# Moving the residual split of the second table pack from the Vector engine to TensorE matmuls with ScalarE copies, and the ScalarE start-up order around it

A Trainium2 kernel in raw Bass, reviewed for correctness before it was run.

## The reference

~~~python
import numpy as np
import jax
import jax.numpy as jnp
def _softmax(x, axis=-1):
    return jax.nn.softmax(x, axis=axis)
def _gelu(x):
    return jax.nn.gelu(x, approximate=True)
def _silu(x):
    return jax.nn.silu(x)
def _sigmoid(x):
    return jax.nn.sigmoid(x)
def _layernorm(x, axis=-1, eps=1e-05):
    m = jnp.mean(x, axis=axis, keepdims=True)
    v = jnp.var(x, axis=axis, keepdims=True)
    return (x - m) / jnp.sqrt(v + eps)
def _scatter_add(tgt, idx, src, axis=0):
    return tgt.at[idx].add(src)
def _segment_sum(src, seg, n):
    return jax.ops.segment_sum(src, seg, n)
kernel_name = 'mk_dlrm_tower_d1_rec_r8_2d8ee4'
def setup_inputs(seed: int=0):
    np.random.seed(seed)
    _w = jnp.asarray
    def _rec_inputs():
        import jax
        import jax.numpy as jnp
        _tk = jax.random.key(seed)
        dense_ctx = jax.random.normal(jax.random.fold_in(_tk, 190), (2048, 16), jnp.float32)
        ids = jnp.stack([jax.random.randint(jax.random.fold_in(_tk, 200 + f), (2048,), 0, v, jnp.int32) for f, v in enumerate([12500, 1250, 1250, 125000, 1000, 1250, 12500, 1000, 12500, 125000, 1000, 12500, 1250, 1000, 125000, 1000])], axis=1)
        tbl_0 = 0.05 * jax.random.normal(jax.random.fold_in(_tk, 500 + 0), (12500, 16), jnp.float32)
        tbl_1 = 0.05 * jax.random.normal(jax.random.fold_in(_tk, 500 + 1), (1250, 16), jnp.float32)
        tbl_2 = 0.05 * jax.random.normal(jax.random.fold_in(_tk, 500 + 2), (1250, 16), jnp.float32)
        tbl_3 = 0.05 * jax.random.normal(jax.random.fold_in(_tk, 500 + 3), (125000, 16), jnp.float32)
        tbl_4 = 0.05 * jax.random.normal(jax.random.fold_in(_tk, 500 + 4), (1000, 16), jnp.float32)
        tbl_5 = 0.05 * jax.random.normal(jax.random.fold_in(_tk, 500 + 5), (1250, 16), jnp.float32)
        tbl_6 = 0.05 * jax.random.normal(jax.random.fold_in(_tk, 500 + 6), (12500, 16), jnp.float32)
        tbl_7 = 0.05 * jax.random.normal(jax.random.fold_in(_tk, 500 + 7), (1000, 16), jnp.float32)
        tbl_8 = 0.05 * jax.random.normal(jax.random.fold_in(_tk, 500 + 8), (12500, 16), jnp.float32)
        tbl_9 = 0.05 * jax.random.normal(jax.random.fold_in(_tk, 500 + 9), (125000, 16), jnp.float32)
        tbl_10 = 0.05 * jax.random.normal(jax.random.fold_in(_tk, 500 + 10), (1000, 16), jnp.float32)
        tbl_11 = 0.05 * jax.random.normal(jax.random.fold_in(_tk, 500 + 11), (12500, 16), jnp.float32)
        tbl_12 = 0.05 * jax.random.normal(jax.random.fold_in(_tk, 500 + 12), (1250, 16), jnp.float32)
        tbl_13 = 0.05 * jax.random.normal(jax.random.fold_in(_tk, 500 + 13), (1000, 16), jnp.float32)
        tbl_14 = 0.05 * jax.random.normal(jax.random.fold_in(_tk, 500 + 14), (125000, 16), jnp.float32)
        tbl_15 = 0.05 * jax.random.normal(jax.random.fold_in(_tk, 500 + 15), (1000, 16), jnp.float32)
        _rk = jax.random.fold_in(_tk, 7)
        r_x0 = -0.000233584 + 0.999828 * jax.random.normal(jax.random.fold_in(_rk, 101), (2048, 39, 16), jnp.float32)
        W_top1 = 0.0606339 * jax.random.normal(jax.random.fold_in(_tk, 801), (272, 512), jnp.float32)
        W_top2 = 0.0441942 * jax.random.normal(jax.random.fold_in(_tk, 802), (512, 256), jnp.float32)
        W_top3 = 0.0625 * jax.random.normal(jax.random.fold_in(_tk, 803), (256, 1), jnp.float32)
        b_top1 = jnp.zeros((512,), jnp.float32)
        b_top2 = jnp.zeros((256,), jnp.float32)
        return (dense_ctx, ids, tbl_0, tbl_1, tbl_2, tbl_3, tbl_4, tbl_5, tbl_6, tbl_7, tbl_8, tbl_9, tbl_10, tbl_11, tbl_12, tbl_13, tbl_14, tbl_15, r_x0, W_top1, b_top1, W_top2, b_top2, W_top3)
    dense_ctx, ids, tbl_0, tbl_1, tbl_2, tbl_3, tbl_4, tbl_5, tbl_6, tbl_7, tbl_8, tbl_9, tbl_10, tbl_11, tbl_12, tbl_13, tbl_14, tbl_15, r_x0, W_top1, b_top1, W_top2, b_top2, W_top3 = _rec_inputs()
    def _L0_rec_setup():
        import jax, jax.numpy as jnp
        import numpy as np
        B, S, F, D, K = (1024, 16, 39, 16, 16)
        key = jax.random.key(seed)
        k1, k2, k3, k4, k5 = jax.random.split(key, 5)
        xl = jax.random.normal(k1, (B, S, D), dtype=jnp.float32)
        x0 = jax.random.normal(k2, (B, F, D), dtype=jnp.float32)
        w = jnp.broadcast_to(jnp.eye(D, dtype=jnp.float32), (K, D, D)) + 0.02 * jax.random.normal(k3, (K, D, D), dtype=jnp.float32)
        alpha = jnp.ones((S * F, K), dtype=jnp.float32) + 0.02 * jax.random.normal(k4, (S * F, K), dtype=jnp.float32)
        hv = jnp.ones((K, D, 1), dtype=jnp.float32) + 0.02 * jax.random.normal(k5, (K, D, 1), dtype=jnp.float32)
        return {'xl': xl, 'x0': x0, 'w': w, 'alpha': alpha, 'hv': hv}
    _L0_rec_all = _L0_rec_setup()
    _L0_rec_in = {k: v for k, v in _L0_rec_all.items() if k in ('w', 'alpha', 'hv')}
    del _L0_rec_all
    return {'dense_ctx': dense_ctx, 'ids': ids, 'tbl_0': tbl_0, 'tbl_1': tbl_1, 'tbl_2': tbl_2, 'tbl_3': tbl_3, 'tbl_4': tbl_4, 'tbl_5': tbl_5, 'tbl_6': tbl_6, 'tbl_7': tbl_7, 'tbl_8': tbl_8, 'tbl_9': tbl_9, 'tbl_10': tbl_10, 'tbl_11': tbl_11, 'tbl_12': tbl_12, 'tbl_13': tbl_13, 'tbl_14': tbl_14, 'tbl_15': tbl_15, 'r_x0': r_x0, 'W_top1': W_top1, 'b_top1': b_top1, 'W_top2': W_top2, 'b_top2': b_top2, 'W_top3': W_top3, 'L0_rec_w': _L0_rec_in['w'], 'L0_rec_alpha': _L0_rec_in['alpha'], 'L0_rec_hv': _L0_rec_in['hv']}
def reference(dense_ctx, ids, tbl_0, tbl_1, tbl_2, tbl_3, tbl_4, tbl_5, tbl_6, tbl_7, tbl_8, tbl_9, tbl_10, tbl_11, tbl_12, tbl_13, tbl_14, tbl_15, r_x0, W_top1, b_top1, W_top2, b_top2, W_top3, L0_rec_w, L0_rec_alpha, L0_rec_hv):
    import jax
    import jax.numpy as jnp
    def _L0_rec_ref(xl, x0, w, alpha, hv):
        import jax, jax.numpy as jnp
        import numpy as np
        B, S, F, D, K = (1024, 16, 39, 16, 16)
        b, s, d = xl.shape
        f = x0.shape[1]
        A = jnp.repeat(x0, s, axis=1)
        Bm = jnp.repeat(xl, f, axis=2).reshape(b, s * f, d)
        out = jnp.einsum('bnh,bnd,nk,khd,kd->bkh', A, Bm, alpha, w, hv[..., 0])
        return out
    e = jnp.stack([tbl_0[ids[:, 0]], tbl_1[ids[:, 1]], tbl_2[ids[:, 2]], tbl_3[ids[:, 3]], tbl_4[ids[:, 4]], tbl_5[ids[:, 5]], tbl_6[ids[:, 6]], tbl_7[ids[:, 7]], tbl_8[ids[:, 8]], tbl_9[ids[:, 9]], tbl_10[ids[:, 10]], tbl_11[ids[:, 11]], tbl_12[ids[:, 12]], tbl_13[ids[:, 13]], tbl_14[ids[:, 14]], tbl_15[ids[:, 15]]], axis=1)
    z = _L0_rec_ref(e, r_x0, L0_rec_w, L0_rec_alpha, L0_rec_hv)
    z = z.reshape(z.shape[0], -1)
    h = jnp.concatenate([z, dense_ctx], axis=1)
    h = jnp.maximum(h @ W_top1 + b_top1, 0.0)
    h = jnp.maximum(h @ W_top2 + b_top2, 0.0)
    y = h @ W_top3
    return y
_drawn_inputs = setup_inputs
def setup_inputs(seed=0):
    import zlib
    import numpy as np
    out = dict(_drawn_inputs(seed))
    spreads = {'b_top1': (0.0, 0.1), 'b_top2': (0.0, 0.1)}
    factors = {}
    for name, (base, spread) in spreads.items():
        noise = np.random.default_rng([zlib.crc32(name.encode()), seed]).standard_normal(out[name].shape)
        drawn = base * np.exp(spread * noise) if base else spread * noise
        out[name] = jnp.asarray(drawn.astype(out[name].dtype))
    for name, factor in factors.items():
        out[name] = (out[name] * factor).astype(out[name].dtype)
    return out
~~~

## The kernel before

This version passed the check below.

Parts that the change does not touch are left out, as marked.

~~~python
from contextlib import ExitStack
import concourse.bass as bass
from concourse import mybir
B, F, S, D, K = 2048, 39, 16, 16, 16
P = 128
HB = 256
NH = B // HB
CH = 2 * HB
NCH = B // CH
UNITS = 2 * ((F + 7) // 8)
BT = CH // P
NT = B // P
FT = (F + 7) // 8
HP = D // 2
QH = HP // 2
CW = 8
ZW = 2 * K
H1, H2 = 512, 256
VOCAB = [12500, 1250, 1250, 125000, 1000, 1250, 12500, 1000, 12500, 125000, 1000, 12500, 1250, 1000, 125000, 1000]
TP = 125
HOT = [4, 1, 2, 5, 12, 7, 10, 13, 15]
N_FIRST = 4
KT = {f: VOCAB[f] // TP for f in HOT}
KT_AT = {f: sum(KT[g] for g in HOT[:n]) for n, f in enumerate(HOT)}
KT_ALL = sum(KT.values())
PACKS = [HOT[:N_FIRST], HOT[N_FIRST:]]
TABLE_LOADS = [[(0, 112), (112, TP)], [(0, TP)]]
PACK_K = [sum(KT[f] for f in pack) for pack in PACKS]
G = 2
GROUP = {f: KT[f] // G for f in HOT}
KINDS = [[4, 7, 10, 13, 15], [1, 2, 5, 12]]
PLACES = [GROUP[fs[0]] for fs in KINDS]
OF_KIND = slice(HOT.index(KINDS[1][0]), HOT.index(KINDS[1][-1]) + 1)
assert HOT[OF_KIND] == KINDS[1] and all(GROUP[f] == PLACES[kind] for kind in range(2) for f in KINDS[kind])
MASK_ORDER = KINDS[0] + KINDS[1]
MASK_AT = {f: sum(GROUP[g] for g in MASK_ORDER[:n]) for n, f in enumerate(MASK_ORDER)}
N_MASK = sum(GROUP.values())
N_PLACES = max(PLACES)
SIZES = [(0, len(HOT), -G), (0, len(HOT), -1)]
ROUND = float(3 << 22)
# ... lines 41 to 49 left out
FRONT_FILLS = [[[1, 2], [4]], [[5]], [[7, 10, 13]], [[12], [15]]]
HALF_FILLS = [[[4, 7, 10, 13]], [[15], [1, 2]], [[5, 12]]]
FILLS = [(_n, _runs) for _n in range(8) for _runs in (FRONT_FILLS if _n == 0 else HALF_FILLS)]
FIRST_FILLS = {_n: 0 if _n == 0 else len(FRONT_FILLS) + (_n - 1) * len(HALF_FILLS) for _n in range(9)}
# ... lines 54 to 64 left out
UH = FT
UNIT_OF = [0, 1, 4, 2, 3]
FILL_OF = [0, 0, 1, 2, 2]
FILL_STEPS = [[0, 1], [2], [3, 4]]
FILL_BLOCKS = [[0, 1], [4], [2, 3]]
X_TILES = 3
STEP_TILE = [0, 0, 1, 2, 2]
LAST_STEP = [1, 2, 4]
TILE_LOADS = [1, 2, 1]
TILE_ROWS = [32, 16, 32]
TILE_AT = [0, 64, 32]
X_ROWS = sum(TILE_ROWS)
NX = 5
NPROD = 4
Y_TILES, QT = 4, 32
GATHERED = [[[f for f in fs if f not in HOT] for fs in ([0, 1, 2, 3, 4, 5, 6], [13, 14, 15], [7, 8, 9, 10, 11, 12])] for n in range(NH)]
FILL_PACK = [max([p for p, pack in enumerate(PACKS[:2]) for f in pack if f < top]) for top in (7, 16, 16)]
# ... lines 82 to 90 left out
WINDOWS = _windows()
# ... lines 92 to 94 left out
EC = max(window_start(f) for f in range(8 * FT)) + CW
assert max(window_start(f) for f in range(16)) + CW <= 7 * D and min(window_start(f) for f in range(32, F)) >= 13 * D
AT_IDENT, AT_H_MASK, AT_K_MASK, AT_ROW = 0, P, 3 * P, 3 * P + K
N_ROW = len(SIZES)
N_CONSTS = AT_ROW + N_ROW
IDS = NH * len(HOT)
STEPS = UH * NH
BEFORE = -1
PLANE_STEPS = {1: [BEFORE, BEFORE], 2: [4, 4], 3: [7, 8], **{n: [UH * (n - 1) - 4, UH * (n - 1) - 3] for n in range(4, NH)}}
PICK_STEPS = {1: [BEFORE, 2, 3], 2: [5, 5, 6], 3: [9, 10, 11], **{n: [UH * (n - 1) - 2, UH * (n - 1) - 1, UH * (n - 1)] for n in range(4, NH)}}
KEEP_STEPS = {1: [1, 2, 3], 2: [5, 6, 7], 3: [9, 10, 11], **{n: [UH * (n - 1) - 1, UH * (n - 1), UH * (n - 1) + 1] for n in range(4, NH)}}
PLANES, PICKS, KEEPS = {}, {}, {}
# ... lines 107 to 116 left out
PE_IDS = 1
JOBS = {BEFORE: [("ids", 0, j) for j in range(0, len(HOT), 2)]}
FIRST_JOBS = N_FIRST // 2
# ... lines 120 to 124 left out
ALL_JOBS = [job for s in sorted(JOBS) for job in JOBS[s]]
JOB_AT = {job: n for n, job in enumerate(ALL_JOBS)}
def last_ids(n):
    return max(JOB_AT[job] for job in JOB_AT if job[:2] == ("ids", n))
CONTRACTS = {2: [0, 1], 3: [2], 4: [3], 5: [4]}
# ... lines 130 to 132 left out
GATHERS_AFTER = [-1, 1, 2]
def x0_loads(tile):
    return sum(TILE_LOADS[was % X_TILES] for was in range(tile % NX, tile + 1, NX))
CB = 8
CW1, CX = H1 // CB, B // CB
def program(nc, t):
    fp32, bf16, fp16, i32 = mybir.dt.float32, mybir.dt.bfloat16, mybir.dt.float16, mybir.dt.int32
    ALU, ACT = mybir.AluOpType, mybir.ActivationFunctionType
    AX = mybir.AxisListType
    ctx = ExitStack()
    with ctx:
        def sb(name, shape, dt):
            return ctx.enter_context(nc.sbuf_tensor(name, shape, dt))
        def sem(name):
            return ctx.enter_context(nc.semaphore(name))
        banks = [ctx.enter_context(nc.psum_tensor(f"bank{n}", [P, 512], fp32)) for n in range(8)]
        win_bank, o_bank, z_bank, t_bank = banks[0:3], banks[3:5], banks[5], banks[6:8]
        ident_at = sb("ident", [P, P], fp32)
        ident = ident_at[:]
        h8_mask = sb("h8_mask", [P, 2], fp32)
        h4_mask = sb("h4_mask", [P, 2], fp32)
# ... lines 154 to 160 left out
        ids_q = sb("ids_q", [IDS, HB], fp32)
        id_q = sb("id_q", [P, NT, len(HOT)], fp32)
        id_r = sb("id_r", [P, NT, len(HOT)], fp32)
        mask = sb("mask", [P, NT, N_MASK], fp32)
        masked = sb("masked", [P, 2, 512], fp32)
# ... lines 166 to 170 left out
        m_w = sb("m_w", [P, UH, 2 * P], fp32)
        table = sb("table", [TP, KT_ALL, D], fp32)
        rest = sb("rest", [TP, KT_ALL, D], fp32)
        low = sb("low", [TP, KT_ALL, D], bf16)
        ids_all = sb("ids_all", [P, NT, S], i32)
        ids_half = sb("ids_half", [IDS, HB], fp16)
        pick = sb("pick", [IDS, IDS], fp16)
        ids_b = sb("ids_b", [P, 2, len(HOT), HB], fp16)
        onehot = sb("onehot", [TP, 2, G, len(HOT), HB], bf16)
        e = sb("e", [P, NT, EC], fp32)
        e_cols = sb("e_cols", [P, 2, 2, UH * P], fp32)
        x0 = sb("x0", [P, NX, HP * HB], fp32)
        warm = sb("warm", [P, 2], fp32)
        prod = sb("prod", [P, NPROD, HP * HB], fp32)
        spare = prod[:].rearrange("p a c -> p (a c)")
        n_win = FT * D // 2 * P // 2
        at_win = 2 * HP * HB
        windows_c = spare[:, at_win:at_win + n_win].bitcast(bf16).rearrange("p (g d c) -> p g d c", g=FT, d=D // 2)
        assert at_win + n_win <= NPROD * HP * HB
        def upper(of):
            return of[:].rearrange("p k d -> p (k d)").bitcast(bf16).rearrange("p (k d h) -> p k d h", d=D, h=2)[:, :, :, 1]
        parts = [upper(table), upper(rest), low[:]]
        zeros = sb("zeros", [P, 512], bf16)
        tower = sb("tower", [P, 12 * HB], fp32)
        h1 = tower[:, 0:4 * HB].rearrange("p (a c) -> p a c", a=H1 // P)
        h2 = tower[:, 4 * HB:8 * HB].rearrange("p (a c) -> p a c", a=H2 // P)
        z_t = tower[:, 8 * HB:12 * HB].rearrange("p (n a c) -> p n a c", n=2, a=2)
        ab_t = tower[:, 0:2 * FT * P].rearrange("p (s m) -> p s m", s=2)
        ctx_x = sb("ctx_x", [32 + D, B], fp32)
        ctx_w = sb("ctx_w", [32 + D, H1], fp32)
        w1_z = sb("w1_z", [P, 2, H1], fp32)
        w2 = sb("w2", [P, H1 // P, H2], fp32)
        b_w3 = sb("b_w3", [P, (H1 + 2 * H2) // P], fp32)
        b1, b2, w3 = b_w3[:, 0:H1 // P], b_w3[:, H1 // P:(H1 + H2) // P], b_w3[:, (H1 + H2) // P:]
        w3_col = sb("w3_col", [P, H2 // P, QT], fp32)
        y_rows = sb("y_rows", [P, 2, 2 * HB // Y_TILES], fp32)
        in_ids = sem("in_ids")
        in_ids_0 = sem("in_ids_0")
# ... lines 209 to 221 left out
        in_h4 = sem("in_h4")
        in_ident = sem("in_ident")
        in_h8 = sem("in_h8")
        in_w_hv = sem("in_w_hv")
        in_alpha = sem("in_alpha")
        in_win = [sem(f"in_win_{n}") for n in range(2)]
        in_table = [sem(f"in_table_{p}") for p in range(2)]
        in_w1 = sem("in_w1")
        in_w2 = sem("in_w2")
        in_b_w3 = sem("in_b_w3")
        in_ctx = sem("in_ctx")
        in_x0 = [sem(f"in_x0_{slot}") for slot in range(NX)]
        gathered = [[sem(f"gathered_{n}_{j}") for j in range(3)] for n in range(NH)]
        y_stored = [sem(f"y_stored_{n}") for n in range(2)]
        warm_set = sem("warm_set")
        ids_cast = sem("ids_cast")
        padded = sem("padded")
        v_made = sem("v_made")
        v_spread = sem("v_spread")
        alpha_split = sem("alpha_split")
        alpha_rest = sem("alpha_rest")
        rest_made = [sem(f"rest_made_{p}") for p in range(2)]
        low_made = [sem(f"low_made_{p}") for p in range(2)]
        zeros_set = sem("zeros_set")
        ab_summed = sem("ab_summed")
        alpha_cleared = sem("alpha_cleared")
        ab_t_kept = sem("ab_t_kept")
        m_summed = sem("m_summed")
        m_kept = sem("m_kept")
        hot_made = sem("hot_made")
        rows_picked = sem("rows_picked")
        rows_masked = sem("rows_masked")
        rows_kept = sem("rows_kept")
        e_spread = sem("e_spread")
        win_turned = sem("win_turned")
        prod_made = sem("prod_made")
        z_summed = sem("z_summed")
        z_kept = sem("z_kept")
        t_filled = sem("t_filled")
        t_emptied = sem("t_emptied")
        N_CTX_LOADS = 4
        block = ctx.enter_context(nc.Block())
        ab_bank = [win_bank[1], win_bank[1], win_bank[2], win_bank[2], win_bank[2]]
        M_SUMS = [([0, 1], z_bank), ([4], win_bank[1]), ([2, 3], win_bank[2])]
        ab_at, in_bank = [0, P, 0, P, 2 * P], [2, 2, 5, 5, 5]
        def fill_at(n, j):
            return 3 * n + j
        def pack_slice(p):
            return slice(KT_AT[PACKS[p][0]], KT_AT[PACKS[p][0]] + PACK_K[p])
        ids_rows = t["ids_half"].rearrange("f (n b) -> (f n) b", n=NH)[0:IDS, :].rearrange("(n f) b -> n f b", n=NH)
        @block.sync
        def _(sp):
            def load_x0(tile):
                n, j = divmod(tile, X_TILES)
                row = n * X_ROWS + TILE_AT[j]
                if tile >= NX:
                    was_n, was_j = divmod(tile - NX, X_TILES)
                    sp.wait_ge(prod_made, was_n * UH + LAST_STEP[was_j] + 1)
                loads = TILE_LOADS[j]
                for i in range(loads):
                    sp.dma_start(x0[i:P:loads, tile % NX, :], t["x0"][row:row + TILE_ROWS[j], :].unsqueeze(1).to_broadcast(
                        [TILE_ROWS[j], P // (TILE_ROWS[j] * loads), HP * HB])).then_inc(in_x0[tile % NX], 16)
            def load_table(p):
                for f in PACKS[p]:
                    rows = t[f"tbl_{f}"].rearrange("(r k) d -> r (k d)", r=TP)
                    for lo, hi in TABLE_LOADS[p]:
                        sp.dma_start(table[lo:hi, KT_AT[f]:KT_AT[f] + KT[f], :].rearrange("r k d -> r (k d)"), rows[lo:hi, :]
                                     ).then_inc(in_table[p], 16)
            def load_ids(n):
                if n >= 2:
                    sp.wait_ge(hot_made, planes_by(n - 2))
                sp.dma_start(ids_b[:, n % 2, :, :].rearrange("p f b -> p (f b)"), ids_rows[n].rearrange("f b -> (f b)").unsqueeze(0)
                             .to_broadcast([P, len(HOT) * HB])).then_inc(in_ids_b[n], 16)
            def load_ctx():
                rows = t["w1_ctx"].rearrange("(r a) c -> r a c", a=CB)
                for at in (0, 32):
                    sp.dma_start(ctx_x[at:at + D, :].rearrange("r (a c) -> r a c", a=CB), rows[:, :, CW1:]).then_inc(in_ctx, 16)
                    sp.dma_start(ctx_w[at:at + D, :].rearrange("r (a c) -> r a c", a=CB), rows[:, :, 0:CW1]).then_inc(in_ctx, 16)
            def store_y(pair):
                sp.wait_ge(t_emptied, JOB_AT["l3", 2 * pair + 1, 0] + 1)
                sp.dma_start(t["out"][2 * pair:2 * pair + 2].rearrange("h (q b) -> (h q) b", q=Y_TILES // 2), y_rows[0:P:QT, pair % 2, :]
                             ).then_inc(y_stored[pair % 2], 16)
# ... lines 304 to 316 left out
            for n in range(2, NH):
                sp.dma_start(ids_rows[n], ids_half[n:IDS:NH, :]).then_inc(ids_stored[1], 16)
            sp.wait_ge(gathered[0][0], 16 * 2 * len(GATHERED[0][0]))
            load_x0(1)
            sp.wait_ge(gathered[0][1], 16 * 2 * len(GATHERED[0][1]))
            load_x0(2)
            sp.wait_ge(gathered[0][2], 16 * 2 * len(GATHERED[0][2]))
            sp.dma_start(b_w3[:], t["b_w3"]).then_inc(in_b_w3, 16)
            sp.wait_ge(ids_stored[1], 16 * (NH - 2))
# ... lines 326 to 360 left out
        def _(dve):
            def make_plane(n, g, pack=None):
# ... lines 363 to 365 left out
                elif g == 0:
                    dve.wait_ge(t_emptied, FIRST_JOBS if pack == 0 else last_ids(n) + 1)
                if g == 0 and n >= 2:
                    dve.wait_ge(rows_picked, FIRST_FILLS[n - 1])
                nc.vector.tensor_scalar(onehot[:, n % 2, g, lo:hi, :], ids_b[0:TP, n % 2, lo:hi, :],
                                        row_of[0:TP, 0:1], float(g), ALU.subtract, ALU.is_equal).then_inc(hot_made, 1)
            def mask_rows(i):
                n, fill = FILLS[i]
                dve.wait_ge(rows_picked, i + 1)
                if i in (0, FIRST_FILLS[1]):
                    dve.wait_ge(mask_made, 1 if i == 0 else 2)
                if i >= 2:
                    dve.wait_ge(rows_kept, i - 1)
# ... lines 379 to 386 left out
            def sum_rows(i):
# ... lines 388 to 401 left out
                made.then_inc(rows_kept, 1)
            def split_table(p):
                ks = pack_slice(p)
                dve.wait_ge(in_table[p], 16 * len(TABLE_LOADS[p]) * len(PACKS[p]))
                nc.vector.tensor_tensor(rest[:, ks, :], table[:, ks, :], parts[0][:, ks, :], ALU.subtract).then_inc(rest_made[p], 1)
                dve.wait_ge(rest_made[p], 1)
                nc.vector.tensor_tensor(low[:, ks, :], rest[:, ks, :], parts[1][:, ks, :], ALU.subtract).then_inc(low_made[p], 1)
            def make_inverse():
                wide_from, wide_to = OF_KIND.start * NH, OF_KIND.stop * NH
# ... lines 411 to 416 left out
            def group_ids():
# ... lines 418 to 421 left out
                nc.vector.tensor_scalar(ids_half[:], ids_q[:], ROUND, -ROUND, ALU.add, ALU.add).then_inc(ids_cast, 1)
            def make_mask(at, lo, hi):
                every = [(m, KINDS[kind], first, number, apart, sum(map(len, KINDS[:kind]))) for kind, m in enumerate(PLACES)
                         for first, number, apart in runs(KINDS[kind])]
# ... lines 426 to 429 left out
                dve.wait_ge(place_made, 3 * at + 1)
                nc.vector.tensor_scalar(id_r[:, lo:hi, :], id_q[:, lo:hi, :], ROUND, -ROUND, ALU.add, ALU.add).then_inc(place_made, 1)
                dve.wait_ge(place_made, 3 * at + 2)
                for m, fs, first, number, apart, col in every:
# ... lines 434 to 438 left out
                for kind, m in enumerate(PLACES):
                    nf = len(KINDS[kind])
                    col = kind * len(KINDS[0])
                    made = nc.vector.tensor_tensor(
                        mask[:, lo:hi, MASK_AT[KINDS[kind][0]]:MASK_AT[KINDS[kind][0]] + nf * m].rearrange("p t (f m) -> p t f m", m=m),
                        id_q[:, lo:hi, col:col + nf].unsqueeze(3).to_broadcast([P, hi - lo, nf, m]),
                        places[:, 0:m].unsqueeze(1).unsqueeze(1).to_broadcast([P, hi - lo, nf, m]), ALU.is_equal)
                made.then_inc(mask_made, 1)
            nc.vector.memset(zeros[:], 0.0).then_inc(zeros_set, 1)
# ... lines 448 to 450 left out
            nc.vector.memset(alpha_p[:], 0.0).then_inc(alpha_cleared, 1)
            dve.wait_ge(in_ident, 16)
            nc.vector.tensor_copy(pick[:], ident[0:IDS, 0:IDS]).then_inc(pick_made, 1)
            for place in range(N_PLACES):
                made = nc.vector.memset(places[:, place:place + 1], float(place))
# ... lines 456 to 464 left out
            for n in range(3):
                src = alpha[:] if n == 0 else alpha_r[:, n - 1, :, :]
                if n > 0:
                    dve.wait_ge(alpha_rest, n)
                nc.vector.tensor_copy(alpha_p[:, :, n, K:2 * K], src).then_inc(alpha_split, 1)
                if n < 2:
                    dve.wait_ge(alpha_split, n + 1)
                    nc.vector.tensor_tensor(alpha_r[:, n, :, :], src, alpha_p[:, :, n, K:2 * K], ALU.subtract).then_inc(alpha_rest, 1)
            for g in range(G):
                make_plane(0, g, 0)
            for g in range(G):
                make_plane(0, g, 1)
            split_table(0)
            dve.wait_ge(v_made, 1)
            for a in range(2):
                made = nc.vector.tensor_tensor(
                    v_diag[:, a, :].rearrange("p (g k h) -> p g k h", g=HP, k=K),
                    v_dk[:, a, :].rearrange("p (g h) -> p g h", g=HP).unsqueeze(2).to_broadcast([P, HP, K, 2]),
                    k_mask.unsqueeze(1).unsqueeze(3).to_broadcast([P, HP, K, 2]), ALU.mult)
            made.then_inc(v_spread, 1)
            split_table(1)
            mask_rows(0)
            mask_rows(1)
            sum_rows(0)
            sum_rows(1)
            dve.wait_ge(in_ids, 16)
            make_mask(1, 2, NT)
            mask_rows(2)
            mask_rows(3)
            sum_rows(2)
            sum_rows(3)
            for plane in PLANES[BEFORE]:
                make_plane(*plane)
            def multiply(s):
                n, g = divmod(s, UH)
                tile = n * X_TILES + STEP_TILE[g]
# ... lines 501 to 524 left out
        def _(act):
            def empty(job):
                kind, n, m = job
                src = t_bank[JOB_AT[job] % 2]
                act.wait_ge(t_filled, JOB_AT[job] + 1)
                if kind == "ids":
                    if n >= 2 and m == 0:
                        act.wait_ge(hot_made, planes_by(n - 2))
                    hi = min(m + 2, len(HOT))
                    made = nc.scalar.copy(ids_b[0:TP, n % 2, m:hi, :].rearrange("p f b -> p (f b)"), src[0:TP, 0:(hi - m) * HB])
                elif kind == "l1":
                    for i in range(2):
                        block = m + 2 * i
                        made = nc.scalar.activation(h1[:, block, :], src[:, i * HB:(i + 1) * HB], ACT.Relu, bias=b1[:, block:block + 1])
                elif kind == "l2":
                    made = nc.scalar.activation(h2[:, m, n % 2 * HB:(n % 2 + 1) * HB], src[:, 0:HB], ACT.Relu, bias=b2[:, m:m + 1])
                else:
                    pair = n // 2
                    if pair >= 2:
                        act.wait_ge(y_stored[pair % 2], 16 * (pair // 2))
                    made = nc.scalar.copy(y_rows[:, pair % 2, :], src[:, 0:2 * HB // Y_TILES])
                made.then_inc(t_emptied, 1)
            def spread_e(n, j):
                act.wait_ge(rows_kept, kept_at(n, FILL_PACK[j]))
                for i in range(j + 1):
                    act.wait_ge(gathered[n][i], 16 * 2 * len(GATHERED[n][i]))
                if n >= 2:
                    act.wait_ge(win_turned, fill_at(n - 2, j) + 1)
                if n == 0 and j == 1:
                    act.wait_ge(padded, 1)
                for ft in FILL_BLOCKS[j]:
                    base, inner = WINDOWS[ft]
                    for lo in range(2):
                        src = bass.AP(e, 2 * n * EC + base + inner * lo, [[NT * EC, P], [EC, 2], [13, 4], [0, 2], [1, CW]])
                        dst = bass.AP(e_cols, n % 2 * 2 * UH * P + ft * P + 2 * CW * lo,
                                      [[4 * UH * P, P], [UH * P, 2], [4 * CW, 4], [CW, 2], [1, CW]])
                        made = nc.scalar.copy(dst, src)
                made.then_inc(e_spread, 1)
            def keep_ab(ft):
                act.wait_ge(ab_summed, in_bank[ft])
                src = ab_bank[ft][:, ab_at[ft]:ab_at[ft] + P].rearrange("p (s m c) -> p s m c", s=2, c=CW)
                for a in range(2):
                    made = nc.scalar.copy(ab_t[:, :, ft * P:(ft + 1) * P].rearrange("p s (m h c) -> p s m h c", h=2, c=CW)[:, a],
                                          src[:, a].unsqueeze(2).to_broadcast([P, 8, 2, CW]))
                made.then_inc(ab_t_kept, 1)
            def keep_z(n):
                act.wait_ge(z_summed, UH * (n + 1))
                nc.scalar.copy(z_t[:, n % 2, :, :].rearrange("p a c -> p (a c)"), z_bank[:]).then_inc(z_kept, 1)
            def cut_m(n, mask):
                units, bank = M_SUMS[n]
                act.wait_ge(m_summed, n + 1)
                for h in range(2):
                    made = nc.scalar.activation(
                        m_w[:, units[0]:units[-1] + 1, :].rearrange("p u (a h) -> p (u a) h", h=2)[:, :, h],
                        bank[:, 0:len(units) * 2 * P].rearrange("p (a h) -> p a h", h=2)[:, :, h], ACT.Copy, scale=mask[:, h:h + 1])
                made.then_inc(m_kept, 1)
            act.dma_start(ids_hot[:], t["ids_t"][0:len(HOT), :].rearrange("f (n b) -> (f n) b", n=NH)).then_inc(in_ids_hot, 16)
            act.dma_start(ident, t["consts"][:, AT_IDENT:AT_IDENT + P]).then_inc(in_ident, 16)
            act.dma_start(small[:], t["consts"][:, AT_K_MASK:N_CONSTS]).then_inc(in_small, 16)
            act.dma_start(alpha[:], t["alpha"].rearrange("(g p) k -> p g k", p=P)).then_inc(in_alpha, 16)
            act.wait_ge(warm_set, 1)
            nc.scalar.activation(warm[:, 1:2], warm[:, 0:1], ACT.Identity)
            act.dma_start(windows_c[:, 0:2], t["windows_c"][:, 0:2].bitcast(bf16)).then_inc(in_win[0], 16)
            act.dma_start(windows_c[:, 2:], t["windows_c"][:, 2:].bitcast(bf16)).then_inc(in_win[1], 16)
            for job in JOBS[BEFORE]:
                empty(job)
            for ft in range(2):
                keep_ab(ft)
            act.wait_ge(in_w_hv, 16)
            for a in range(2):
                made = nc.scalar.activation(v_dk[:, a, :], w_hv[:, a, 0:D], ACT.Copy, scale=w_hv[:, a, D:D + 1])
            made.then_inc(v_made, 1)
            for ft in range(2, FT):
                keep_ab(ft)
            act.wait_ge(in_h8, 16)
            act.wait_ge(in_h4, 16)
            spread_e(0, 0)
            cut_m(0, h4_mask[:])
            cut_m(1, h8_mask[:])
            spread_e(0, 1)
            cut_m(2, h4_mask[:])
            for s in range(STEPS):
                n, g = divmod(s, UH)
                jobs = JOBS.get(s, [])
                if g == 0 and n > 1 and n % 2 == 1:
                    empty(jobs[0])
                    jobs = jobs[1:]
                if g == 0 and n > 0:
                    keep_z(n - 1)
                if g in (0, 1) and s > 0:
                    spread_e(n, g + 1)
                elif g == 3 and n + 1 < NH:
                    spread_e(n + 1, 0)
                if s == UH:
                    act.wait_ge(in_b_w3, 16)
                for job in jobs:
                    empty(job)
            keep_z(NH - 1)
            for job in JOBS[STEPS]:
                empty(job)
        @block.tensor
        def _(pe):
            def fill_t(job):
                kind, n, m = job
                at = JOB_AT[job]
                out = t_bank[at % 2]
                if at >= 2:
                    pe.wait_ge(t_emptied, at if kind == "l1" and m == 0 else at - 1)
                if kind == "ids":
                    pe.wait_ge(ids_cast, 1)
                    for f in range(m, min(m + 2, len(HOT))):
                        row = f * NH + n
                        made = nc.tensor.matmul(out[0:TP, (f - m) * HB:(f - m + 1) * HB], pick[:, row:row + 1].to_broadcast([IDS, TP]),
                                                ids_half[:], start=True, stop=True)
                elif kind == "l1":
                    if m == 0:
                        for block in range(H1 // P):
                            rows = slice(32 * (block % 2), 32 * (block % 2) + D)
                            nc.tensor.matmul(t_bank[(at + block) % 2][:, block // 2 * HB:(block // 2 + 1) * HB],
                                             ctx_w[rows, block * P:(block + 1) * P], ctx_x[rows, n * HB:(n + 1) * HB],
                                             start=block < 2, stop=False, skip_group_check=True)
                        pe.wait_ge(z_kept, n + 1)
                    for i in range(2):
                        w = slice((m + 2 * i) * P, (m + 2 * i + 1) * P)
                        for a in range(2):
                            made = nc.tensor.matmul(out[:, i * HB:(i + 1) * HB], w1_z[:, a, w], z_t[:, n % 2, a, :],
                                                    start=False, stop=a == 1, skip_group_check=True)
                elif kind == "l2":
                    for k in (0, 2, 1, 3):
                        if m == 0:
                            pe.wait_ge(t_emptied, JOB_AT["l1", n, k % 2] + 1)
                        made = nc.tensor.matmul(out[:, 0:HB], w2[:, k, m * P:(m + 1) * P], h1[:, k, :], start=k == 0, stop=k == 3)
                else:
                    yw = 2 * HB // Y_TILES
                    if n == 1:
                        pe.wait_ge(w3_set, 1)
                    for k in range(H2 // P):
                        pe.wait_ge(t_emptied, JOB_AT["l2", n, k] + 1)
                        for q in range(Y_TILES):
                            made = nc.tensor.matmul(out[q * QT:(q + 1) * QT, 0:yw], w3_col[:, k, :], h2[:, k, q * yw:(q + 1) * yw],
                                                    start=k == 0, stop=k == H2 // P - 1)
                made.then_inc(t_filled, 1)
            def pick_rows(i):
                n, fill = FILLS[i]
                if n == 0:
                    pe.wait_ge(hot_made, G if i < 2 else 2 * G)
                else:
                    pe.wait_ge(hot_made, planes_by(n))
                if i >= 2:
                    pe.wait_ge(rows_masked, i - 1)
                at, first = 0, True
                for fs in spans(fill):
                    for tile in range(2):
                        for f in fs:
                            m = GROUP[f]
                            for g in range(G):
                                for part in range(3):
                                    made = nc.tensor.matmul(o_bank[i % 2][:, at:at + m * D], onehot[:, n % 2, g, HOT.index(f), tile * P:(tile + 1) * P],
                                                            parts[part][:, KT_AT[f] + g * m:KT_AT[f] + (g + 1) * m, :], start=first,
                                                            stop=g == G - 1 and part == 2, skip_group_check=True)
                                    first = False
                            at += m * D
                made.then_inc(rows_picked, 1)
            def turn_windows(n, j):
                if n == 0 and j > 0:
                    pe.wait_ge(m_kept, 2 if j == 1 else 3)
                if n > 0:
                    pe.wait_ge(prod_made, UH * (n - 1) + FILL_STEPS[j][-1] + 1)
                pe.wait_ge(e_spread, fill_at(n, j) + 1)
                at = FILL_BLOCKS[j][0] * P
                for i in range(len(FILL_STEPS[j])):
                    for bt in range(2):
                        if len(FILL_STEPS[j]) == 2:
                            src = e_cols[:, n % 2, bt, at + i:at + 2 * P:2]
                        else:
                            src = e_cols[:, n % 2, bt, at:at + P]
                        made = nc.tensor.transpose(win_bank[j][:, i * HB + bt * P:i * HB + (bt + 1) * P], src, ident)
                made.then_inc(win_turned, 1)
            def contract(s):
                n, g = divmod(s, UH)
                if g == 0 and n > 0:
                    pe.wait_ge(z_kept, n)
                if n == 0 and g in (0, 2, 3):
                    pe.wait_ge(m_kept, 1 if g == 0 else 2 if g == 2 else 3)
                pe.wait_ge(prod_made, s + 1)
                for hp in range(HP):
                    a, q = divmod(hp, QH)
                    made = nc.tensor.matmul(z_bank[q * ZW:(q + 1) * ZW, a * HB:(a + 1) * HB], m_w[:, UNIT_OF[g], hp * ZW:(hp + 1) * ZW],
                                            prod[:, s % NPROD, hp * HB:(hp + 1) * HB], start=g == 0 and a == 0, stop=g == UH - 1,
                                            skip_group_check=True)
                made.then_inc(z_summed, 1)
            def sum_ab(ft):
                for part in range(3):
                    for odd in range(2):
                        for q in range(QH):
                            made = nc.tensor.matmul(
                                ab_bank[ft][q * 2 * K:(q + 1) * 2 * K, ab_at[ft]:ab_at[ft] + P],
                                alpha_p[:, ft, part, (1 - odd) * K:(3 - odd) * K], windows_c[:, ft, 2 * q + odd, :],
                                start=part == 0 and odd == 0 and ab_at[ft] == 0, stop=part == 2 and odd == 1, skip_group_check=True)
                made.then_inc(ab_summed, 1)
            def sum_m(n):
                units, bank = M_SUMS[n]
                for i, g in enumerate(units):
                    for a in range(2):
                        if g < 4:
                            w = ab_t[:, a, g // 2 * 2 * P + g % 2:(g // 2 + 1) * 2 * P:2]
                        else:
                            w = ab_t[:, a, 4 * P:]
                        made = nc.tensor.matmul(bank[:, i * 2 * P:(i + 1) * 2 * P], w, v_diag[:, a, :], start=a == 0, stop=a == 1)
                made.then_inc(m_summed, 1)
            pe.wait_ge(zeros_set, 1)
            for _ in range(6):
                nc.tensor.matmul(win_bank[0][:], zeros[:, 0:P], zeros[:], start=True, stop=True)
            pe.wait_ge(pick_made, 1)
            for job in JOBS[BEFORE]:
                fill_t(job)
            pe.wait_ge(alpha_split, 3)
            pe.wait_ge(in_win[0], 16)
            sum_ab(0)
            sum_ab(1)
            pe.wait_ge(low_made[0], 1)
            pick_rows(0)
            pick_rows(1)
            pe.wait_ge(in_win[1], 16)
            for ft in range(2, FT):
                sum_ab(ft)
            pe.wait_ge(low_made[1], 1)
            pick_rows(2)
            pick_rows(3)
            pe.wait_ge(in_ident, 16)
            turn_windows(0, 0)
            pe.wait_ge(v_spread, 1)
            pe.wait_ge(ab_t_kept, FT)
            sum_m(0)
            for i in PICKS[BEFORE]:
                pick_rows(i)
            sum_m(1)
            sum_m(2)
            for s in range(STEPS):
                n, g = divmod(s, UH)
                if s == 2:
                    for unit in CONTRACTS[2]:
                        contract(unit)
                    for i in PICKS[2]:
                        pick_rows(i)
# ... lines 770 to 774 left out
                elif g == 4 and n + 1 < NH:
                    turn_windows(n + 1, 0)
                fills = PICKS.get(s, []) if s > 2 else []
                units = CONTRACTS.get(s, []) if s not in (0, 2, 4) else []
                if s == UH * (NH - 1):
                    contract(units[0])
                    units = units[1:]
                for job in JOBS.get(s, []):
                    if job[0] == "l3":
                        fill_t(job)
# ... lines 785 to 789 left out
                if s == UH:
                    for i in fills:
                        pick_rows(i)
                    turn_windows(n, 1)
                    pe.wait_ge(in_ctx, 16 * N_CTX_LOADS)
                    pe.wait_ge(in_w1, 16)
                if s == UH + 2:
                    pe.wait_ge(in_w2, 16)
                for job in JOBS.get(s, []):
                    if job[0] != "l3":
# ... lines 800 to 822 left out
def kernel(**inputs):
# ... lines 824 to 845 left out
    t = {name.removesuffix("_dram"): nc.dram_tensor(name, value.shape, mybir.dt.from_np(value.dtype), kind="ExternalInput").ap()
         for name, value in arrays.items()}
    t["ids_half"] = nc.dram_tensor("ids_half_dram", (S, B), mybir.dt.float16).ap()
    t["w1_ctx_parts"] = nc.dram_tensor("w1_ctx_parts_dram", (3, D, CB, CW1 + CX), mybir.dt.bfloat16).ap()
    out = nc.dram_tensor("out_dram", (B, 1), mybir.dt.float32, kind="ExternalOutput").ap()
# ... lines 851 to 854 left out
~~~

## The change

The three-part bf16 split of the second pack of hot tables leaves the Vector engine, which is busy at start-up. TensorE forms the first remainder in the two idle `t_bank` banks as identity times table minus the upper half. ScalarE copies it to `rest`, TensorE subtracts the upper half of `rest` in the same accumulation, and ScalarE copies the second remainder to `low` as bf16. ScalarE's work is also arranged so that the first spread of embedding columns starts earlier, while TensorE sums the remaining alpha windows.

~~~diff
--- before.py
+++ after.py
@@ -189,8 +189,9 @@
         assert at_win + n_win <= NPROD * HP * HB
         def upper(of):
             return of[:].rearrange("p k d -> p (k d)").bitcast(bf16).rearrange("p (k d h) -> p k d h", d=D, h=2)[:, :, :, 1]
         parts = [upper(table), upper(rest), low[:]]
+        minus = sb("minus", [P, P], bf16)
         zeros = sb("zeros", [P, 512], bf16)
         tower = sb("tower", [P, 12 * HB], fp32)
         h1 = tower[:, 0:4 * HB].rearrange("p (a c) -> p a c", a=H1 // P)
         h2 = tower[:, 4 * HB:8 * HB].rearrange("p (a c) -> p a c", a=H2 // P)
@@ -241,8 +242,10 @@
         alpha_split = sem("alpha_split")
         alpha_rest = sem("alpha_rest")
         rest_made = [sem(f"rest_made_{p}") for p in range(2)]
         low_made = [sem(f"low_made_{p}") for p in range(2)]
+        rest_summed = sem("rest_summed")
+        minus_made = sem("minus_made")
         zeros_set = sem("zeros_set")
         ab_summed = sem("ab_summed")
         alpha_cleared = sem("alpha_cleared")
         ab_t_kept = sem("ab_t_kept")
@@ -265,8 +268,10 @@
         M_SUMS = [([0, 1], z_bank), ([4], win_bank[1]), ([2, 3], win_bank[2])]
         ab_at, in_bank = [0, P, 0, P, 2 * P], [2, 2, 5, 5, 5]
         def fill_at(n, j):
             return 3 * n + j
+        REST_PIECES = [(0, 512, t_bank[0]), (512, PACK_K[1] * D, t_bank[1])]
+        REST_AT = KT_AT[PACKS[1][0]] * D
         def pack_slice(p):
             return slice(KT_AT[PACKS[p][0]], KT_AT[PACKS[p][0]] + PACK_K[p])
         ids_rows = t["ids_half"].rearrange("f (n b) -> (f n) b", n=NH)[0:IDS, :].rearrange("(n f) b -> n f b", n=NH)
         @block.sync
@@ -481,9 +486,8 @@
                     v_diag[:, a, :].rearrange("p (g k h) -> p g k h", g=HP, k=K),
                     v_dk[:, a, :].rearrange("p (g h) -> p g h", g=HP).unsqueeze(2).to_broadcast([P, HP, K, 2]),
                     k_mask.unsqueeze(1).unsqueeze(3).to_broadcast([P, HP, K, 2]), ALU.mult)
             made.then_inc(v_spread, 1)
-            split_table(1)
             mask_rows(0)
             mask_rows(1)
             sum_rows(0)
             sum_rows(1)
@@ -559,8 +563,14 @@
                         dst = bass.AP(e_cols, n % 2 * 2 * UH * P + ft * P + 2 * CW * lo,
                                       [[4 * UH * P, P], [UH * P, 2], [4 * CW, 4], [CW, 2], [1, CW]])
                         made = nc.scalar.copy(dst, src)
                 made.then_inc(e_spread, 1)
+            def keep_rest(n):
+                act.wait_ge(rest_summed, n + 1)
+                out = rest if n == 0 else low
+                for lo, hi, bank in REST_PIECES:
+                    made = nc.scalar.copy(out[:].rearrange("p k d -> p (k d)")[:, REST_AT + lo:REST_AT + hi], bank[0:TP, 0:hi - lo])
+                made.then_inc(rest_made[1] if n == 0 else low_made[1], 1)
             def keep_ab(ft):
                 act.wait_ge(ab_summed, in_bank[ft])
                 src = ab_bank[ft][:, ab_at[ft]:ab_at[ft] + P].rearrange("p (s m c) -> p s m c", s=2, c=CW)
                 for a in range(2):
@@ -585,18 +595,23 @@
             act.wait_ge(warm_set, 1)
             nc.scalar.activation(warm[:, 1:2], warm[:, 0:1], ACT.Identity)
             act.dma_start(windows_c[:, 0:2], t["windows_c"][:, 0:2].bitcast(bf16)).then_inc(in_win[0], 16)
             act.dma_start(windows_c[:, 2:], t["windows_c"][:, 2:].bitcast(bf16)).then_inc(in_win[1], 16)
+            act.wait_ge(in_ident, 16)
+            nc.scalar.mul(minus[:], ident, -1.0).then_inc(minus_made, 1)
             for job in JOBS[BEFORE]:
                 empty(job)
             for ft in range(2):
                 keep_ab(ft)
             act.wait_ge(in_w_hv, 16)
             for a in range(2):
                 made = nc.scalar.activation(v_dk[:, a, :], w_hv[:, a, 0:D], ACT.Copy, scale=w_hv[:, a, D:D + 1])
             made.then_inc(v_made, 1)
+            keep_rest(0)
+            spread_e(0, 0)
             for ft in range(2, FT):
                 keep_ab(ft)
+            keep_rest(1)
             act.wait_ge(in_h8, 16)
             act.wait_ge(in_h4, 16)
             spread_e(0, 0)
             cut_m(0, h4_mask[:])
@@ -663,8 +678,24 @@
                         for q in range(Y_TILES):
                             made = nc.tensor.matmul(out[q * QT:(q + 1) * QT, 0:yw], w3_col[:, k, :], h2[:, k, q * yw:(q + 1) * yw],
                                                     start=k == 0, stop=k == H2 // P - 1)
                 made.then_inc(t_filled, 1)
+            def sum_rest(n):
+                if n == 0:
+                    pe.wait_ge(in_table[1], 16 * len(TABLE_LOADS[1]) * len(PACKS[1]))
+                    pe.wait_ge(t_emptied, len(JOBS[BEFORE]))
+                    pe.wait_ge(minus_made, 1)
+                    rows = table[:].rearrange("p k d -> p (k d)")
+                    for lo, hi, bank in REST_PIECES:
+                        nc.tensor.matmul(bank[0:TP, 0:hi - lo], ident[0:TP, 0:TP], rows[:, REST_AT + lo:REST_AT + hi], start=True, stop=False,
+                                         skip_group_check=True)
+                else:
+                    pe.wait_ge(rest_made[1], 1)
+                for lo, hi, bank in REST_PIECES:
+                    ks = slice((REST_AT + lo) // D, (REST_AT + hi) // D)
+                    made = nc.tensor.matmul(bank[0:TP, 0:hi - lo], minus[0:TP, 0:TP], parts[n][:, ks, :], start=False, stop=n == 1,
+                                            skip_group_check=True)
+                made.then_inc(rest_summed, 1)
             def pick_rows(i):
                 n, fill = FILLS[i]
                 if n == 0:
                     pe.wait_ge(hot_made, G if i < 2 else 2 * G)
@@ -745,14 +776,16 @@
             pe.wait_ge(low_made[0], 1)
             pick_rows(0)
             pick_rows(1)
             pe.wait_ge(in_win[1], 16)
+            pe.wait_ge(in_ident, 16)
+            sum_rest(0)
             for ft in range(2, FT):
                 sum_ab(ft)
+            sum_rest(1)
             pe.wait_ge(low_made[1], 1)
             pick_rows(2)
             pick_rows(3)
-            pe.wait_ge(in_ident, 16)
             turn_windows(0, 0)
             pe.wait_ge(v_spread, 1)
             pe.wait_ge(ab_t_kept, FT)
             sum_m(0)
~~~

## The check

The check is the build for the chip, then a run in the instruction-level simulator with its race detector on. The run must end, and the outputs must be finite and agree with the reference within bounds. The ways it can end:

A. it passes
B. a data race: two accesses to the same memory (SBUF, PSUM or DRAM) that nothing orders, a PSUM bank conflict among them
C. a semaphore race: a wait that different increments can meet, or an increment or clear that is not ordered with a wait and can change what the wait sees
D. deadlock or hang: instructions wait on each other for ever, whether the build finds the cycle, the simulator stops, or the run times out
E. NaN or inf turns up in an output or on the way
F. wrong values: finite, but they differ from the reference by more than the check allows
G. a read of memory that was never written or still holds another tile's data, or an access out of bounds
H. the build refuses the kernel: no space, an operand or instruction that the hardware rules do not allow, or a check of the builder such as low-precision accumulation
I. the chip stops the program with an error

## The review, before the run

**`e_cols` and `e_spread`: the least trusted place.** The ScalarE prologue now reads `keep_rest(0)`, `spread_e(0, 0)`, the `keep_ab` loop, `keep_rest(1)`, the two mask waits, and then `spread_e(0, 0)` again. The new call was added and the old one stayed. Each call writes blocks 0 and 1 of `e_cols` half 0 and ends with `made.then_inc(e_spread, 1)`.

TensorE waits with `pe.wait_ge(e_spread, fill_at(n, j) + 1)`:

- `turn_windows(0, 0)` needs 1, which the first spread supplies. The second spread writes the same `e_cols` columns 0 to 2P that the transposes read. After `low_made[1]`, ScalarE goes on to the second spread while TensorE goes on to `pick_rows(2)`, `pick_rows(3)` and the transposes. TensorE does not wait for the second increment, and for n = 0 `spread_e` has no `win_turned` wait. The read and the rewrite are unordered. The bytes are equal, but a race detector does not excuse that.
- `turn_windows(0, 1)` needs 2, which the second `spread_e(0, 0)` now supplies instead of `spread_e(0, 1)`. Its other wait is `m_kept` at 2, met by `cut_m(1)`, which ScalarE runs just before `spread_e(0, 1)`. TensorE may therefore read block 4 (columns 4P to 5P) while it is being written, or before. At that point those columns are unwritten, so NaN can follow.
- Every later wait on `e_spread` is also one short. `turn_windows(1, 0)` needs 4, and `spread_e(0, 2)` already brings the count to 4.

All increments come from ScalarE in program order, so the semaphore itself is not ambiguous. The fault is missing order on SBUF data.

**Deadlock.** The early spread waits for `rows_kept` from fills 0 and 1. These need `rows_picked` 2, which TensorE reaches before `sum_rest(0)`, and `v_made`, which ScalarE raises before `keep_rest(0)`. `keep_rest(0)` needs `sum_rest(0)`, and `sum_rest(1)` needs `rest_made[1]` from `keep_rest(0)`. No cycle is visible, and a surplus increment only releases waits sooner.

**`t_bank`.** `sum_rest(0)` waits for `t_emptied` at `len(JOBS[BEFORE])`, so the id copies have left both banks. `sum_rest(1)` writes only after `rest_made[1]`, which follows both reads of `keep_rest(0)`. The next `fill_t` follows `low_made[1]` on TensorE, hence both reads of `keep_rest(1)`. Safe.

**Accumulation.** Each bank gets one `start=True` matmul over partitions 0 to 124, and later matmuls add on the same columns. The Trainium skill's "PSUM — Partial Sum Buffer" allows a synchronised read in the middle of a group. `skip_group_check=True` covers the group check. Safe.

**Shapes.** `PACK_K` is 38 and 42. The pieces are 512 and 160 columns, each within one bank. `REST_AT` is 608, giving k slices 38:70 and 70:80. A 3-D moving operand with a flat output is already used in `pick_rows`. Safe.

**`table`, `rest`, `low`.** The `in_table[1]` wait is 16 × 1 × 5 = 80, matching five loads. ScalarE writes only pack 1 and the Vector engine only pack 0. `pick_rows(2)` follows `low_made[1]`. Safe.

**`minus` and `ident`.** `minus` is written whole after `in_ident`, and TensorE waits for `minus_made`. TensorE's own `in_ident` wait moved ahead of its first use. The values 0 and -1 are exact in bf16.

**Numerics.** Table minus its truncated upper half is exact in fp32, and so is the next remainder before the bf16 rounding that was there before. Safe.

**Space.** `minus` costs 256 bytes per partition, and two semaphores are added. The visible buffers come to roughly 190 KiB, so a refusal is unlikely.

The double spread is certain from the text. The remaining doubt is whether the race is reported before the unwritten read or its NaN.

Chances: A 4%, B 77%, C 4%, D 3%, E 4%, F 1%, G 5%, H 2%, I 0%.

Forecast: B.

## The result

The version failed with a data race.

~~~text
RaceCondition: Single-core race (core 0)
WRITE(e_cols) without proper synchronization with prior op WRITE(e_cols) which is Activation instruction #22, but this WRITE is only synchronized with Activation instructions through #21.
Prior Instruction I-965 : ACT TensorCopy wait:S[gathered_0_0]>=96 out=[dt.float32@e_cols_set:[[2560, 128], [640, 2], [32, 4], [1, 16]]] in=[dt.float32@e_set:[[4208, 128], [263, 2], [13, 4], [0, 2], [1, 8]]] 
Current Instruction I-985 : ACT TensorCopy wait:S[gathered_0_0]>=96 out=[dt.float32@e_cols_set:[[2560, 128], [640, 2], [32, 4], [1, 16]]] in=[dt.float32@e_set:[[4208, 128], [263, 2], [13, 4], [0, 2], [1, 8]]] 
~~~

## The repair

A later version passed the same check. Against the failing version:

~~~diff
--- before.py
+++ after.py
@@ -607,19 +607,18 @@
                 made = nc.scalar.activation(v_dk[:, a, :], w_hv[:, a, 0:D], ACT.Copy, scale=w_hv[:, a, D:D + 1])
             made.then_inc(v_made, 1)
             keep_rest(0)
             spread_e(0, 0)
             for ft in range(2, FT):
                 keep_ab(ft)
             keep_rest(1)
             act.wait_ge(in_h8, 16)
             act.wait_ge(in_h4, 16)
-            spread_e(0, 0)
             cut_m(0, h4_mask[:])
             cut_m(1, h8_mask[:])
             spread_e(0, 1)
             cut_m(2, h4_mask[:])
             for s in range(STEPS):
                 n, g = divmod(s, UH)
                 jobs = JOBS.get(s, [])
                 if g == 0 and n > 1 and n % 2 == 1:
                     empty(jobs[0])
~~~

## Why

**The fault.** The change adds a call `spread_e(0, 0)` after `keep_rest(0)`. The old call after `act.wait_ge(in_h4, 16)` stays. Fill (0, 0) is therefore spread twice, both times into blocks 0 and 1 of half 0 of `e_cols`.

Reuse of a half is normally ordered by `act.wait_ge(win_turned, fill_at(n - 2, j) + 1)`, which stands under `if n >= 2:`. With n = 0, the second call has only the `rows_kept` and `gathered` waits, and the first call already met those.

**How the message arises.** Both reported copies carry `wait:S[gathered_0_0]>=96`, the last wait in front of the first copy. `GATHERED[0][0]` is [0, 3, 6], and 16 × 2 × 3 is 96. So each is the copy for ft = 0, lo = 0 in its own call.

Their numbers fit if each wait takes one:

- four copies of the first call: 4
- three `keep_ab` calls of one wait and two copies: 9
- `keep_rest(1)`: 3
- the two mask waits: 2
- the second call's waits: 2

That is 20, the distance from I-965 to I-985.

The message's #21 and #22 fit as well, if DMA starts count and `JOBS[BEFORE]` holds only the five printed id jobs. That gives six DMA starts, the warm activation, the `minus` multiply, five id copies, four `keep_ab` copies, two `v_dk` activations and two `keep_rest(0)` copies: 21. The first spread copy is then #22.

ScalarE learns that #21 has finished by a round trip. `keep_rest(0)` raises `rest_made[1]` on its last copy. `sum_rest(1)` waits for that and raises `rest_summed` to 2, and `keep_rest(1)` waits for 2. Nothing ScalarE waits for between the two spreads depends on `e_spread`. The first `turn_windows` comes after `sum_rest(1)`, and ScalarE's next wait on what follows it, `m_summed`, is in `cut_m(0)`, after the second spread. So #22 is not known to be complete when I-985 writes the same bytes.

**A second consequence.** Each call also ends with `made.then_inc(e_spread, 1)`, so the count is one too high from then on. `turn_windows(0, 1)` waits for 2, which the duplicate supplies before block 4 is written. The run stopped before showing this.

**The repair.** It deletes one line, the later `spread_e(0, 0)`; the rest of its hunk is context. The second write of the reported pair is gone, the duplicate's unordered rewrite under TensorE's transposes is gone, and `e_spread` again counts one per fill. This is a cure. A ScalarE wait on `e_spread` before the duplicate might quiet this message but would leave the count wrong (not run).

The `sum_rest` and `keep_rest` work, the `minus` tile and the moved `in_ident` wait are untouched, and the repaired version passed with them.

**Not settled.** The numbering assumptions above are not confirmed by the tool. Which later failure would have appeared had this race been let through is also not shown.

## On a chip

The reported pair by itself would probably do no harm, since both copies write the same values and the Trainium skill's "PSUM — Partial Sum Buffer" calls ScalarE's queue strict FIFO. The surplus increment could do real harm: by the code, TensorE may transpose blocks of `e_cols` before ScalarE has written them, giving stale or unwritten embeddings. That rests on the code's wait values; no chip run is shown.

## The review in hindsight

The review chose the right letter and found the cause. The deciding step was reading the ScalarE prologue in order and noting "The new call was added and the old one stayed", then counting `e_spread` against `fill_at(n, j) + 1`.

It named a different pair for the race. It wrote "The read and the rewrite are unordered", meaning TensorE's transposes against ScalarE's second spread. The tool reported the second spread against the first, both on ScalarE.

The review remarked that "All increments come from ScalarE in program order" and never asked whether program order on one engine also orders two writes for the race detector. The code hinted that it might not: in `split_table` the Vector engine waits on its own `rest_made[p]` before its next instruction reads `rest`. In `spread_e` the wait that orders reuse of a half, `win_turned`, is skipped for n = 0. Listing what ScalarE waits for between the two calls would have shown that nothing proves the first spread complete.

The doubt it left, race or unwritten read first, was settled for the race.

## What to carry to other kernels

When a change moves a call to an earlier place, check that the old call is gone, and count calls per fill against the semaphore's wait values. A duplicated producer rewrites a buffer and can also release later waits on its counter one step early.

The race detector can reject two writes to the same bytes by one engine when no wait shows that the first has finished, even if the values are equal. If a helper's reuse guard is conditional, as with `if n >= 2:`, check that the calls which skip it really are first uses.
